# A change to a kernel

A Trainium2 kernel in raw Bass for eight cores. Each change is traced through the code before it is run; then its result is given, and at the end why.

## The inputs

The reference program's inputs, by name, type and shape, before any split over the cores:

~~~text
L0_attn_x: float32 [4, 2048, 2048]
L0_attn_Wq: float32 [2048, 1024]
L0_attn_Wk: float32 [2048, 1024]
L0_attn_Wkg1: float32 [2048, 16]
L0_attn_Wkg2: float32 [16, 1024]
L0_attn_bkg2: float32 [1024]
L0_attn_Wv: float32 [2048, 2048]
L0_attn_Wg: float32 [2048, 2048]
L0_attn_bg: float32 [2048]
L0_attn_Wo: float32 [2048, 2048]
L0_ffn_w_gate: float32 [8192, 2048]
L0_ffn_w_up: float32 [8192, 2048]
L0_ffn_w_down: float32 [2048, 8192]
~~~

## The kernel

This version passes the check below. Parts that the changes do not touch are left out, as marked.

~~~python
import contextlib
import numpy as np
import concourse.bass as bass
import concourse.mybir as mybir
from concourse.bass_utils import run_bass_kernel_spmd
F32 = mybir.dt.float32
BF16 = mybir.dt.bfloat16
FP16 = mybir.dt.float16
FP8 = mybir.dt.float8e4
I8T = mybir.dt.int8
U16 = mybir.dt.uint16
AF = mybir.ActivationFunctionType
OP = mybir.AluOpType
AX = mybir.AxisListType
D = 2048
H = 8
DV = 256
CH = 128
TOK = 1024
NCH = TOK // CH
GA = 512
CPG = GA // CH
# ... lines 23 to 42 left out
class Own:
    def __init__(self, h, sem):
        self.h, self.sem, self.n, self.last, self.met = h, sem, {}, None, {}
    def __call__(self, instr, sem=None):
        sem = self.sem if sem is None else sem
        self.n[sem.name] = self.n.get(sem.name, 0) + 1
# ... lines 49 to 51 left out
    def wait(self):
        if self.last:
            self.h.wait_ge(*self.last)
    def need(self, tok):
        if tok and self.met.get(tok[0].name, 0) < tok[1]:
            self.met[tok[0].name] = tok[1]
            self.h.wait_ge(*tok)
# ... lines 59 to 68 left out
STEPS_GU = gate_up_order()
NGU = len(STEPS_GU)
DN1, DNJ, LAST = NGU + 48, NGU + 96, NGU + 106
NSTEP = NGU + 112
# ... lines 73 to 82 left out
FIRST_C = max(s for s in range(NGU) if 0 in STEPS_GU[s][2]) + 1
LAG = 3
LAST_1 = [FIRST_C - 1 + LAG, NGU - 1 + LAG]
# ... lines 86 to 88 left out
        self.i, self.slot, self.what, self.step = i, i % RING, what, step
# ... lines 90 to 93 left out
class Job:
    def __init__(self, n, what, entry, pos, eng, count, slot, prev):
        self.n, self.what, self.entry, self.pos = n, what, entry, pos
# ... lines 97 to 99 left out
def entry_table():
# ... lines 101 to 105 left out
    def add_job(what, entry, eng, slots):
        count[eng] += 1
        slot = slots[turn[0] % len(slots)]
        turn[0] += 1
        jobs.append(Job(len(jobs), what, entry, entry.i if entry else len(ents) - 1, eng, count[eng],
                        slot, last.get(slot)))
        last[slot] = jobs[-1]
    def add_sum(eng, slots):
        what = next(sums)
        sums_left[what[0]] -= 1
        add_job(what, None, eng, slots)
    def add_early(what, slots):
        first[what] = Early(what)
        add_job(what, None, "t", slots)
        jobs[-1].early, first[what].job = first[what], jobs[-1]
    def add(what, step, slots):
        e = Entry(len(ents), what, step)
        ents.append(e)
        if what in first:
            e.of = first[what]
            e.of.stored = True
        else:
            first[what] = e
            add_job(what, e, "t", slots)
            e.job = jobs[-1]
        return e
    for eng in SUMS_ATT:
# ... lines 133 to 139 stand in the diff
        at_step.append(add((kind, oc), s, slots))
        dma = max(dma, pe - 8.0) + (JOB + COPY * (oc < NS) if new else COPY)
        pe = max(pe, dma - 8.0) + 3.45 * len(grps) + (
            0.45 if LAST_1[0] + LEAD[0] <= s < LAST_1[0] + LEAD[0] + 32 else 0.0)
        dma += 0.4 * len(grps) * (kind == "u") + 0.76 * (LAST_1[0] + 2 <= s < LAST_1[0] + 34)
        n = 0
        while n < len(grps) and s >= NS + 2:
            if sums_left["u"] and (dma + JOB <= pe or sums_left["u"] > FIRST_UP - 6 - s):
                add_sum("a", slots)
                dma += JOB
            elif sums_left["d"] and not sums_left["u"] and dma + JOB <= pe:
                add_sum("a", slots)
                dma += JOB
                sd = s
            elif nd < len(EARLY) and sd and not sums_left["d"] and s > sd + 3 and dma + JOB + COPY <= pe:
                add_early(("d", EARLY[nd]), slots)
                nd += 1
                dma += JOB + COPY
            else:
                break
            n += 1
    for s in range(112):
        at_step.append(add(("d", s % 48 if s < 96 else s - 48), NGU + s, (0, 1, 2, 7)))
    ns, nl, ne = [0] * RING, [0] * RING, [0] * 8
    for j in jobs:
        if j.early:
            ne[j.slot] += 1
            j.early.nstore = ne[j.slot]
    for e in ents:
        if e.stored:
            ns[e.slot] += 1
            e.nstore = ns[e.slot]
        if e.of is not None:
            nl[e.slot] += 1
            e.nload = nl[e.slot]
    return ents, at_step, jobs
ENTS, ENT_AT, JOBS = entry_table()
SUMS, FJOBS = JOBS[:len(SUMS_ATT)], JOBS[len(SUMS_ATT):]
def sums_done(kind, eng):
# ... lines 179 to 185 stand in the diff
def copies_after(step):
    return [e for e in ENTS if e.of is not None and ENTS[e.i - RING].step + 1 == step]
STEP_SUM = [None] + [1 + max(s for s in range(NGU) for j in jobs_of_step(s)
                             if j.eng != "t" and j.what[0] == kind) for kind in "ud"]
for m in (1, 2):
    assert min(s for s in range(NSTEP) for j in jobs_of_step(s)
               if j.what[0] == "gud"[m] and j.eng == "t") > STEP_SUM[m] + 1
class Transform:
    def __init__(self, n, nq, rot, t_had, vfree, afree, base, prep=None, lag=1):
        self.n, self.nq = n, nq
        self.t_stats, self.t_xh, self.t_tr = prep or ([], [], [])
        self.had = [t_had + q for q in range(nq)]
        self.out = [nq + q if q < rot else q - rot for q in range(nq)]
        free = [x for x in range(nq + 4) if x not in self.out]
        free = sorted(free, key=lambda x: (x < nq, x)) if rot < nq else free
        spare, self.M, self.A = free[0], free[1], free[2:4]
        idx, self.pairs = list(self.out), []
        def rec(lo, m):
            nonlocal spare
            if m == 1:
                return
            rec(lo, m // 2)
            rec(lo + m // 2, m // 2)
            for i in range(m // 2):
                a, b = lo + i, lo + m // 2 + i
                sa, sb = idx[a], idx[b]
# ... lines 212 to 215 left out
        self.finals = [x for p in self.pairs if p[4] for x in (p[2], p[1])]
        self.free = [spare, self.M] + self.A
        self.b_hb, self.b_fw, self.b_ab, self.b_mx, self.b_bc, self.b_q = base
        np_, na = len(self.pairs), nq
        self.t_pair, self.t_abs, self.t_max = [None] * np_, [None] * na, [None] * na
        t, ip, ia, im, vb, ab = t_had, 0, 0, 1, 0.0, 0.0
        while im < na:
# ... lines 223 to 226 left out
            while im < na and vb > 0 and self.t_abs[im] is not None and self.t_abs[im] < t:
                self.t_max[im] = t
                im, vb = im + 1, vb - 1.3
            while ia < na and ab > 0:
# ... lines 231 to 233 left out
                if ia >= 2 and self.t_max[max(1, ia - 2)] is None:
                    break
                self.t_abs[ia] = t
                ia, ab = ia + 1, ab - 2.0
            t += 1
        self.t_fold = t
        self.t_col = t + (3 if n else 2)
        self.t_bc = t + (4 if n else 3)
        t = self.t_bc
        self.t_q, self.t_qc = [], []
        vb, ab = vfree(t), afree(t)
        while len(self.t_qc) < nq:
            while len(self.t_q) < nq and vb > 0 and (len(self.t_q) < 4 or
                                                     len(self.t_qc) > len(self.t_q) - 4):
                self.t_q.append(t)
                vb -= 2.4
            while len(self.t_qc) < len(self.t_q) and ab > 0 and self.t_q[len(self.t_qc)] <= t:
                self.t_qc.append(t)
                ab -= 2.0
            t += 1
            vb, ab = vfree(t), afree(t)
        self.t_end = t
class Long:
    def __init__(self, n, last, base):
        nq = 16
        self.n, self.nq, self.idx = n, nq, list(range(nq))
        self.t_stats, self.t_xh, self.t_tr, self.pairs = [], [], [], []
        self.spare, self.M, self.A = nq, nq + 1, [nq + 2, nq + 3]
        self.free = [self.spare, self.M] + self.A
        self.b_bc, self.b_q = base
        self.t_load = last + 2
        self.had = [last + LEAD[n - 2] + q for q in range(2 * nq)]
        self.t_abs = [None] * nq
        self.t_max = [None] + [self.had[2 * j + 1] + 1 for j in range(1, nq)]
        self.t_fold = max(self.t_max[-1], STEP_SUM[2]) + 1
        self.t_col = self.t_fold + (3 if n == 2 else 2)
        self.t_bc = self.t_fold + (5 if n == 2 else 3)
        self.t_q = [self.t_bc + i for i in range(nq)]
        self.t_qc = list(self.t_q)
        t = self.t_qc[-1] + 1
        self.t_end = t
XF = [
# ... lines 276 to 285 stand in the diff
        for g in grps if kind == "u" else ():
            first.setdefault(s + LAG, []).append((g, oc))
            done[g, oc // 4] = s + LAG + 1
    for (g, q), s in sorted(done.items(), key=lambda x: (x[1], x[0])):
        saves.setdefault(s, []).append((g, q))
    u = 48
    for s in range(NSTEP):
        for g, oc in first.get(s, ()):
            unit["first", g, oc] = u
            u += 1
        for x in XF[2:]:
            if s in x.had:
                unit["second", x.n - 2, s - x.had[0]] = u
                u += 2
    return first, saves, unit
FIRST_AT, SAVE_AT, HB = pass_table()
assert XF[0].t_end <= 0 and XF[1].t_end < FIRST_1 and STEP_SUM[1] > XF[1].t_bc + 2
DOWN_FIRST = STEP_SUM[2] + 2 < XF[2].t_col
assert DOWN_FIRST or XF[2].t_bc + 2 < STEP_SUM[2] and STEP_SUM[2] + 2 < NGU
def wo_order(G, u):
    if G:
        return u % 4, u // 4
    return (u // 4, u % 4) if u < 8 else (2 + u % 2, (u - 8) // 2)
RU, B4, n_ru, n_b4 = {}, {}, 0, 0
for d in range(5):
    for c in range(NCH):
        us = [("v", d, c)] + ([("s", d, 0), ("s", d, 1)] if c == 1 else []) if d < 4 else []
# ... lines 313 to 325 left out
def build():
# ... lines 327 to 349 left out
    SEM = lambda name: top.enter_context(nc.semaphore(name))
# ... lines 351 to 358 left out
    rstdo = RA("rstdo", [128, 2 * NCH], F32)
# ... lines 360 to 375 left out
    KB = 1024
    O_X, O_R, O_P0, O_K, O_Q0, O_Q1 = 0, 32 * KB, 64 * KB, 96 * KB, 128 * KB, 144 * KB
    O_W, O_M = 160 * KB, 184 * KB
# ... lines 379 to 382 left out
    x_res = AT("x_res", [128, NCH, D], BF16, O_X)
# ... lines 384 to 394 left out
    xh_pre = AT("xh_pre", [128, NCH, D], BF16, O_K)
    kp = AT("kp", [128, NCH, 1024], BF16, O_Q0)
# ... lines 397 to 409 left out
    dl = AT("dl", [128, H * NCH], F32, O_M + 19 * KB + 512)
    bso = AT("bso", [128, 2 * NCH, 6], F32, O_M + 18 * KB)
    mvo = AT("mvo", [128, 2 * NCH, 2], F32, O_M + 18 * KB + 512)
    idb_t, mask_t = im_t[:, 0:128], im_t[:, 128:256]
    kq = AT("kq", [128, H, NCH, 2, CH], BF16, O_K)
    o_h = AT("o_h", [128, H, NCH, DV], FP16, O_K)
    wq_s = [AT(f"wq_s{i}", [128, 16, 128], BF16, O_Q0 + 4 * KB * i) for i in range(4)]
    gkln = AT("gkln", [128, 1024], FP16, O_Q1)
    gkc = AT("gkc", [128, NCH, CH], F32, O_Q1 + 2 * KB)
    e1 = [AT(f"e1_{i}", [128, 1024], BF16, O_Q1 + (6, 12)[i] * KB) for i in range(2)]
    e3 = [AT(f"e3_{i}", [128, 1024], BF16, O_Q1 + (8, 14)[i] * KB) for i in range(2)]
    rmask = AT("rmask", [128, NCH, CH], FP16, O_Q1 + 10 * KB)
# ... lines 422 to 425 left out
    v_p = AT("v_p", [128, NCH, 2 * DV], BF16, O_M)
# ... lines 427 to 431 left out
    a_t = [AT(f"a_t{c}", [128, D], FP16, O_M + 4 * KB * c) for c in range(CPG)]
# ... lines 433 to 438 left out
    SLOTS = [xT_q + xh, xT_q + xh] + [
        [quad(P2[g], q) for q in range(16)] + [quad(xq[g], q).bitcast(FP16) for q in range(4)]
        for g in range(2)]
    XQ_DST = [[quad(xq[g], q) for q in range(4)] for g in range(2)] + [
        [SLOTS[2 + g][XF[2 + g].idx[q]].bitcast(BF16) for q in range(16)] for g in range(2)]
    y_t = [[SLOTS[2 + g][XF[2 + g].free[c]] for c in range(CPG)] for g in range(2)]
    late = [SLOTS[2][XF[2].idx[q]] for q in range(16)]
# ... lines 446 to 476 left out
    s_av, s_ar, s_x1 = SEM("attn_var"), SEM("attn_rstd"), SEM("x1_ready")
# ... lines 478 to 487 left out
    s_pv, s_pr, s_xh = SEM("prep_var"), SEM("prep_rstd"), SEM("xhat_ready")
    s_hb, s_hbe = SEM("had_bank_done"), SEM("had_bank_evacuated")
# ... lines 490 to 533 left out
    def int8_tile(x, i):
        buf = SLOTS[x.n][x.A[i % 4 // 2]].bitcast(I8T)
# ... lines 536 to 549 left out
    def tensor_program(t):
# ... lines 551 to 636 left out
        for q in range(32):
# ... lines 638 to 644 left out
            for c in range(NCH):
                mm = t.matmul(out=ps[q % 4][:, 0:512], lhsT=xh_pre[:, c, j * 128:(j + 1) * 128],
                              rhs=kp[:, c, half * 512:(half + 1) * 512], start=(c == 0),
                              stop=(c == NCH - 1))
# ... lines 649 to 739 left out
        def o_transposes(h, vh):
# ... lines 741 to 743 left out
            for c in range(NCH):
# ... lines 745 to 771 left out
        for d in range(5):
            e, f = d - 1, d - 2
            for c in range(NCH):
# ... lines 775 to 791 left out
        def wo_part(G, u, js):
            cb, ci = wo_order(G, u)
            for j in js:
                mm = t.matmul(out=ps[u % 4][:, 0:512],
                              lhsT=P_T[G][:, pj(G, j), ci * 128:(ci + 1) * 128],
                              rhs=wo_s[cb][:, j, :], start=(j == 0), stop=(j == 15))
            if js[-1] == 15:
                mm.then_inc(s_wm, 1)
        def wo_unit(G, u):
            if G == 0 and u in (4, 8, 9):
                t.wait_ge(s_wo[wo_order(G, u)[0]], 16)
            t.wait_ge(s_we, 16 * G + u - 3)
            wo_part(G, u, range(16))
# ... lines 805 to 808 left out
        for ci in range(CPG):
            wo_part(0, ci, range(12))
# ... lines 811 to 815 left out
        for ci in range(CPG):
            wo_part(0, ci, range(12, 16))
        def weight_sums(n):
            t.wait_ge(s_sr, n + 1)
            t.wait_ge(s_oe, 4 * NCH) if n == 0 else t.wait_ge(s_bcc, 4 if n == 1 or DOWN_FIRST else 5)
# ... lines 821 to 824 left out
        def prep_transposes(x, c):
            t.wait_ge(s_xh, x.n * CPG + c + 1)
            if x.n == 0 and c == 0:
                t.wait_ge(s_b4e, n_b4)
                t.wait_ge(s_tu, 7 * H)
                t.wait_ge(s_oe, 4 * NCH)
            for half in range(2):
                u = x.n * 24 + 2 * c + half
                if u >= 3:
                    t.wait_ge(s_hbe, u - 2)
# ... lines 835 to 839 left out
        def hadamard_quad(x, q):
            src = SLOTS[x.n][q]
            if q == 0:
                t.wait_ge(s_hbe, x.b_hb)
            for jo in range(4):
                u = x.b_hb + 4 * q + jo
                t.wait_ge(s_hbe, u - 2)
                for j in range(4):
                    neg = bin(j & jo).count("1") % 2
                    mm = t.matmul(out=ps[4 + u % 3][:, 0:512],
                                  lhsT=hpm_t[:, neg * 128:(neg + 1) * 128],
                                  rhs=src[:, j * 512:(j + 1) * 512], start=(j == 0), stop=(j == 3))
                mm.then_inc(s_hb, 1)
        def first_pass(g, oc, k):
            u = HB["first", g, oc]
            t.wait_ge(s_gue, k + 1)
            t.wait_ge(s_hbe, u - 2)
            t.matmul(out=ps[4 + u % 3][:, 0:512], lhsT=hpm_t[:, 0:128], rhs=P2[g][:, oc, :],
                     start=True, stop=True).then_inc(s_hb, 1)
        def second_pass(g, h):
            t.wait_ge(s_hld[h // 4], 16 * (g + 1))
            for i in range(2):
                u = HB["second", g, h] + i
                t.wait_ge(s_hbe, u - 2)
# ... lines 864 to 881 left out
        def beside(step):
            for g, oc in FIRST_AT.get(step, ()):
                first_pass(g, oc, [k for k, gg in UNITS[step - LAG] if gg == g][0])
            for x in XF:
                for c, at in enumerate(x.t_tr):
                    if at == step:
# ... lines 888 to 892 left out
                if step == x.t_col:
                    max_transposes(x)
                if step == x.t_bc:
                    broadcast(x, 0)
                if step == x.t_bc + 1 and x.n < 2:
# ... lines 898 to 903 left out
        def gate_up(step):
            e = ENT_AT[step]
# ... lines 906 to 914 left out
        def down_part(step, g, tok, bank):
            k4 = (step - NGU) % 16
            w = tq[ENT_AT[step].slot][:].rearrange("p j c -> p (j c)")
# ... lines 918 to 924 left out
        def down(step):
            b, k4 = (step - NGU) // 16, (step - NGU) % 16
            wait_tile(ENT_AT[step])
# ... lines 928 to 940 left out
        def down_last():
            for g in range(2):
                for tok in range(CPG):
                    for step in range(LAST, NSTEP):
                        if g == 0 and tok == 0:
                            wait_tile(ENT_AT[step])
                        mm = down_part(step, g, tok, 4 * g + tok)
                    mm.then_inc(s_dnb, 1)
        for step in range(WO0 + 4, 0):
# ... lines 950 to 953 left out
        for step in range(LAST):
# ... lines 955 to 960 left out
    def vector_program(v):
        own = Own(v, own_v)
# ... lines 963 to 967 left out
        def x_stats(n):
            v.wait_ge(s_xin[n % 2], 16 * (n // 2 + 1))
            if n >= 1:
                own.wait()
# ... lines 972 to 974 left out
            own.wait()
# ... lines 976 to 1042 left out
        own.wait()
        own(v.memset(rmask[:, :, 0:1], 0.0))
        own.wait()
# ... lines 1046 to 1053 left out
        for h in range(H):
# ... lines 1055 to 1066 left out
            v.tensor_tensor(out=kq[:, h, :, 0, :], in0=kq[:, h, :, 0, :],
                            in1=e3[h % 2][:].rearrange("p (c f) -> p c f", c=NCH),
# ... lines 1069 to 1074 left out
        def state0(d, i):
            r = RU[("s", d, i)]
            v.wait_ge(s_rm, r + 1)
            own.need(tok_S.get((d % 2, i)))
# ... lines 1079 to 1096 left out
        def state_bf(e, c):
# ... lines 1098 to 1102 left out
            for hh in range(2):
                own.need(tok_T.get((e % 2, hh)))
                src, dst, col = T_s[e % 2][:, hh, :], S_b[n % 2][:, hh, :], 8 * (2 * e + hh) + c - 1
                if c == 0:
                    i = v.tensor_copy(out=dst, in_=src)
                else:
                    i = v.tensor_scalar(out=dst, in0=src, scalar1=dl[:, col:col + 1], scalar2=None,
                                        op0=OP.mult, op1=OP.bypass)
                tok_S[e % 2, hh] = own(i, s_sb)
        def state(e, c):
            v.wait_ge(s_kv, 7 * e + c + 1)
            for hh in range(2):
                own.need(tok_S.get((e % 2, hh)))
# ... lines 1116 to 1126 left out
        def o_aggr(e):
            own.wait()
            if e >= 1:
                v.wait_ge(s_on, e)
            for n in range(2 * NCH):
                own(v.bn_aggr(out=mvo[:, n, :], in_=bso[:, n, :]), s_ov if n == 2 * NCH - 1 else None)
        def o_norm(e, part):
            v.wait_ge(s_or, e + 1)
            for n in range(NCH * part, NCH * part + NCH):
# ... lines 1136 to 1138 left out
                own(i, s_on if n == 2 * NCH - 1 else None)
# ... lines 1140 to 1146 left out
        for d in range(5):
            e, f = d - 1, d - 2
            for c in range(NCH):
# ... lines 1150 to 1154 left out
                    if c == 1:
                        state0(d, 0)
                        state0(d, 1)
                if e >= 0 and c in (0, 2, 4):
                    block(e, c // 2 + 1)
                if d < 4 and c == 6:
                    block(d, 0)
                if f >= 0 and c >= 4:
                    gate_o(2 * f + (c - 4) // 2, c % 2)
                if d < 4 and c == 7:
                    state_bf(d, 0)
                if f >= 0 and c == 0:
                    o_stats(f, 7)
                    o_aggr(f)
                if e >= 0:
                    gates(e, c)
                    if c >= 1:
                        o_stats(e, c - 1)
                if f >= 0 and c in (1, 2):
                    o_norm(f, c - 1)
        o_stats(3, 7)
        o_aggr(3)
        o_norm(3, 0)
        o_norm(3, 1)
        for h in (6, 7):
            gate_o(h, 0)
            gate_o(h, 1)
# ... lines 1182 to 1194 stand in the diff
            v.wait_ge(s_xl[G], 16)
            own.need(tok)
            own(v.tensor_tensor(out=x_res[:, 4 * G + ci, :], in0=x_res[:, 4 * G + ci, :], in1=a[:],
                                op=OP.add), s_x1)
        def weight_sums(n):
            lo = 64 * (n == 1)
            v.wait_ge(s_wab, sums_done("gud"[n], "a"))
            v.wait_ge(s_wav, sums_done("gud"[n], "v"))
            if n:
                v.wait_ge(s_sm, n)
            own(v.tensor_reduce(out=sred[:, 0:1], in_=scol[:, lo:lo + 64], axis=AX.X, op=OP.add), s_sr)
        def weight_scales(n):
            col = slice(n, n + 1)
            v.wait_ge(s_sm, n + 1)
            own(v.tensor_scalar(out=s_col[:, col], in0=ps[7][:, 0:1], scalar1=1.0 / (D * I8),
                                scalar2=EPS, op0=OP.mult, op1=OP.max))
            own.wait()
            own(v.tensor_scalar(out=s127[:, col], in0=s_col[:, col], scalar1=1.0 / 127.0,
                                scalar2=None, op0=OP.mult, op1=OP.bypass))
            own(v.reciprocal(out=is_col[:, col], in_=s_col[:, col]), s_sc2)
        weight_sums(0)
        bank7, max16 = ps[7], psh[7]
        written = [{} for _ in XF]
        scaled = [None] * len(XF)
# ... lines 1219 to 1226 stand in the diff
        def clamp_early(e):
            v.wait_ge(s_wsc, e.job.count)
            v.tensor_scalar(out=early_tile(e), in0=wfb[e.job.slot][:].bitcast(I8T)[:, 0:D],
                            scalar1=1.0, scalar2=-1.0, op0=OP.min, op1=OP.max,
                            saturate=False).then_inc(s_ter, 1)
        def stats(src, c):
            for i in range(4):
                own(v.bn_stats(out=bst[:, c, 6 * i:6 * i + 6], in_=src[:, i * 512:(i + 1) * 512]))
        def aggregate(c, sem=None):
            own.wait()
            own(v.bn_aggr(out=mv[:, c, :], in_=bst[:, c, :]), sem)
        def xhat(x, c):
            v.wait_ge(s_pr, x.n * CPG + c + 1)
            if x.n == 1 and c == 0:
                v.wait_ge(s_xq, 4)
            v.tensor_scalar(out=xh[c], in0=x_res[:, x.n * CPG + c, :], scalar1=mv[:, c, 0:1],
                            scalar2=rstd[:, c:c + 1], op0=OP.subtract,
                            op1=OP.mult).then_inc(s_xh, 1)
        def butterfly(x, p):
            sa, sb, sp, quads, final = x.pairs[p]
            S, w = SLOTS[x.n], written[x.n]
            v.wait_ge(s_hbe, x.b_hb + 4 * (quads + 1))
            for slot in (sa, sb, sp):
                own.need(w.get(slot))
            w[sp] = own(v.tensor_tensor(out=S[sp], in0=S[sa], in1=S[sb], op=OP.add),
                        s_fw if final else None)
            own.need(w[sp])
            w[sb] = own(v.tensor_tensor(out=S[sb], in0=S[sa], in1=S[sb], op=OP.subtract),
                        s_fw if final else None)
            w[sa] = w[sb]
        def max_take(x, j):
            S, w = SLOTS[x.n], written[x.n]
            v.wait_ge(s_ab, x.b_ab + j + 1)
            own.need(w.get(x.M))
            w[x.M] = own(v.tensor_tensor(out=S[x.M], in0=S[x.A[0]] if j == 1 else S[x.M],
# ... lines 1262 to 1273 stand in the diff
            tok = own(v.tensor_tensor(out=S[x.M], in0=S[x.A[0]] if j == 1 else S[x.M],
                                      in1=S[x.A[j % 2]], op=OP.max))
            w[x.M], w[x.A[0]], w[x.A[1]] = tok, tok, tok
        def fold(x):
            m = SLOTS[x.n][x.M]
            own.wait()
            own(v.tensor_tensor(out=m[:, 0:1024], in0=m[:, 0:1024], in1=m[:, 1024:2048], op=OP.max))
            own.wait()
            own(v.tensor_tensor(out=m[:, 0:512], in0=m[:, 0:512], in1=m[:, 512:1024], op=OP.max),
                s_mr)
        def diag(x, i, col):
            d = SLOTS[x.n][x.M if i else x.spare].bitcast(F32)[:, 512:1024]
            own.wait()
            for c in range(CPG):
                own(v.tensor_scalar(out=d[:, c * 128:(c + 1) * 128], in0=idf_t,
                                    scalar1=col[:, c:c + 1], scalar2=None, op0=OP.mult,
                                    op1=OP.bypass), s_dg if c == CPG - 1 else None)
        def columns(x):
            g = x.n % 2
            v.wait_ge(s_mtp, x.n + 1)
            own(v.tensor_reduce(out=amx[:], in_=max16[:, 0:512].rearrange("p (c f) -> p c f", c=CPG),
                                axis=AX.X, op=OP.max))
            own.wait()
            if x.n < 2:
                own(v.tensor_scalar(out=am1[g][:], in0=amx[:], scalar1=CW2 / HS, scalar2=EPS,
                                    op0=OP.mult, op1=OP.max))
                own.wait()
                own(v.reciprocal(out=kcol[:], in_=am1[g][:]))
                own.wait()
# ... lines 1303 to 1308 left out
            else:
                own(v.tensor_tensor(out=amx[:], in0=amx[:], in1=am1[g][:], op=OP.mult))
                own.wait()
                own(v.tensor_scalar(out=gcol[:], in0=amx[:], scalar1=CW8 / HS, scalar2=EPS,
                                    op0=OP.mult, op1=OP.max))
                own.wait()
                own(v.reciprocal(out=kcol[:], in_=gcol[:]))
                own.wait()
                own(v.tensor_tensor(out=kcol[:], in0=kcol[:], in1=am1[g][:], op=OP.mult))
                own.wait()
# ... lines 1319 to 1323 left out
        def bcast_copy(x, i):
            v.wait_ge(s_bc, x.b_bc + i + 1)
            dst = bc_g[x.n][:] if i else SLOTS[x.n][x.spare].bitcast(F32)[:, 0:512]
            tok = own(v.tensor_copy(out=dst, in_=bank7[:, 0:512]), s_bcc)
            if i == 0:
                scaled[x.n] = tok
        def quantise(x, i):
            own.need(scaled[x.n])
            if i >= 4:
                v.wait_ge(s_xq, x.b_q + i - 3)
            S = SLOTS[x.n]
            k = S[x.spare].bitcast(F32)[:, 0:512]
            v.tensor_tensor(out=int8_tile(x, i).rearrange("p (j f) -> p j f", j=4),
                            in0=S[x.idx[i]].rearrange("p (j f) -> p j f", j=4),
# ... lines 1338 to 1340 left out
        def final_stats(g, cb, toks):
            for c in toks:
                v.wait_ge(s_dev, (24 if cb == 3 else g * 12 + 4 * cb) + (4 * g if cb == 3 else 0) + c + 1)
                own(v.bn_stats(out=bsty[g][:, c, 6 * cb:6 * cb + 6],
                               in_=y_t[g][c][:, cb * 512:(cb + 1) * 512]))
                if cb == 3:
                    own.wait()
                    own(v.bn_aggr(out=mvy[g][:, c, :], in_=bsty[g][:, c, :]), s_fv)
        def final_sum(g, c):
            v.wait_ge(s_fr, 4 * g + c + 1)
            tok = own(v.tensor_scalar(out=y_t[g][c], in0=y_t[g][c], scalar1=mvy[g][:, c, 0:1],
                                      scalar2=rstdy[g][:, c:c + 1], op0=OP.subtract, op1=OP.mult))
            v.wait_ge(s_x1l[1 + c], 16) if g else v.wait_ge(s_x1l[0], 16 * CPG)
            if g == 0 and c >= 2:
                v.wait_ge(s_yst[c % 2], 32)
            own.need(tok)
            for h in range(2):
                own(v.tensor_tensor(out=out_t[4 * g + c][h], in0=y_t[g][c][:, h * 1024:(h + 1) * 1024],
                                    in1=x1_t[g][c][:, h * 1024:(h + 1) * 1024], op=OP.add), s_fo)
        def beside(step):
            for x in XF:
                for c, at in enumerate(x.t_stats):
                    if at == step:
                        x1_sum(x.n, c)
                        own.wait()
                        stats(x_res[:, x.n * CPG + c, :], c)
                        aggregate(c, s_pv)
                for c, at in enumerate(x.t_xh):
                    if at == step:
                        xhat(x, c)
                for p in range(len(x.pairs)):
                    if x.t_pair[p] == step:
# ... lines 1373 to 1383 stand in the diff
                        quantise(x, i)
        def maxima(step):
            for x in XF[2:]:
                for i in range(x.nq):
                    if x.t_q[i] == step:
                        quantise(x, i)
# ... lines 1390 to 1396 stand in the diff
                n, P, tok = pending.pop(0)
                v.wait_ge(s_sig, n + 1)
                own.need(tok)
                silu_at[0] = own(v.tensor_tensor(out=P, in0=P, in1=sig_scr[n % 4][:], op=OP.mult), s_sg)
        silu_at, n_gate = [None], [0]
        def gate_up(step):
            kind, oc, _ = STEPS_GU[step]
            if step == FIRST_C:
                v.wait_ge(s_x1s, 16 * NCH)
            if step >= FIRST_C and kind == "g" and oc in (0, 8, 16):
                wait_job(v, [j for j in JOBS if j.slot == 3 + oc // 8][-1])
            if step in (FIRST_UP, NGU - 1):
                silu(0)
            for k, g in UNITS[step]:
                P = P2[g][:, oc, :]
                v.wait_ge(s_gu, k + 1)
                if kind == "g":
                    tok = own(v.tensor_tensor(out=P, in0=ps[k % 4][:, 0:512], in1=bc_g[g][:],
                                              op=OP.mult), s_gue)
                    pending.append((n_gate[0], P, tok))
                    n_gate[0] += 1
                    silu(1)
                else:
                    own.need(silu_at[0])
# ... lines 1421 to 1436 stand in the diff
                if step == STEP_SUM[n] + 1:
                    weight_scales(n)
            if step < NGU:
                gate_up(step)
            maxima(step)
            for j in jobs_of_step(step):
                if j.entry:
                    clamp(j.entry)
                elif j.early:
                    clamp_early(j.early)
            if step < NGU:
                continue
            d = step - NGU - 17
            if d >= 0 and d % 16 == 0:
                final_stats(d // 48, d // 16 % 3, range(CPG))
        for g in range(NG):
            for c in range(CPG):
                final_stats(g, 3, (c,))
                final_sum(g, c)
    def scalar_program(s):
        own = Own(s, own_a)
        s.wait_ge(s_set, 1)
        sums = iter([j for j in SUMS if j.eng == "a"])
        def weight_abs(j):
            job_loaded(s, j)
            w = wfb[j.slot][:]
            s.activation(out=w, in_=w, func=AF.Abs,
# ... lines 1464 to 1467 left out
        def x_rstd(n):
# ... lines 1469 to 1473 left out
            own.wait()
            own(s.activation(out=rstdx[:, n % 2:n % 2 + 1], in_=rstdx[:, n % 2:n % 2 + 1],
                             func=AF.Exp, scale=-0.5), s_lr)
# ... lines 1477 to 1485 left out
        def gate_ln(n, half):
            w = 2 * n + half
            s.wait_ge(s_zm, w + 1)
            own(s.activation(out=ps[6][:, 0:512], in_=ps[6][:, 0:512], func=AF.Exp, scale=-1.0))
            own.wait()
# ... lines 1491 to 1494 left out
        def decay(n, half):
# ... lines 1496 to 1501 left out
            s.activation(out=dec_of(n, half)[:], in_=ps[2 + half][:, 0:512], func=AF.Exp,
                         scale=-1.0 / 16.0, bias=-LN16).then_inc(s_dec, 1)
        own(s.activation(out=rstdx[:, 0:1], in_=cst_t[:, 1:2], func=AF.Ln, bias=EPS))
        own.wait()
# ... lines 1506 to 1548 left out
        def gate_own(h):
# ... lines 1550 to 1554 left out
            for half in range(2):
                own(s.activation(out=ps[4 + half][:, 0:512], in_=ps[4 + half][:, 0:512],
                                 func=AF.Exp, scale=-1.0))
            own.wait()
# ... lines 1559 to 1562 left out
        def decays(h):
# ... lines 1564 to 1567 left out
            own(s.activation(out=e1[h % 2][:], in_=flat, func=AF.Exp, scale=-1.0 / 16.0))
            own(s.activation(out=e3[h % 2][:], in_=flat, func=AF.Exp, scale=1.0 / 16.0, bias=-LN16))
            s.activation(out=dl[:, 8 * h:8 * h + 8], in_=gkc[:, :, CH - 1], func=AF.Exp,
                         scale=-1.0 / 16.0).then_inc(s_e, 1)
# ... lines 1572 to 1594 left out
        def gate_sig(e, n):
            r, h, oc, half = RU[("g", e, n)], 2 * e + n // 4, n // 2 % 2, n % 2
            s.wait_ge(s_rm, r + 1)
            if e == 0 and n == 0:
                s.wait_ge(s_ked, H)
            s.activation(out=P_T[half][:, pj(half, 2 * h + oc), :], in_=ps[r % 3][:, 0:512],
                         func=AF.Sigmoid, bias=bg_c[:, 2 * h + oc:2 * h + oc + 1]
                         ).then_inc(s_sig2, 1)
        def o_rstd(e):
            s.wait_ge(s_ov, e + 1)
            own(s.activation(out=rstdo[:], in_=mvo[:, :, 1], func=AF.Ln, bias=EPS))
            own.wait()
            own(s.activation(out=rstdo[:], in_=rstdo[:], func=AF.Exp, scale=-0.5), s_or)
        for d in range(5):
            e, f = d - 1, d - 2
            for c in range(NCH):
                if e >= 0 and not (d == 4 and c == 7):
                    o_copy(e, c)
                if f >= 0 and c == 1:
                    o_rstd(f)
                if d == 4 and c == 6:
                    o_copy(e, 7)
                if e >= 0:
                    gate_sig(e, c)
                sum_some((1, 2, 1, 1, 1, 2, 1, 0)[c] if 0 < d < 4 else 1 if d == 0 else c < 5)
        o_rstd(3)
        def wo_copy(G, u):
# ... lines 1622 to 1631 stand in the diff
            col = slice(n % 4, n % 4 + 1)
            own(s.activation(out=rstdw[:, col], in_=mvw[:, col, 1], func=AF.Ln, bias=EPS))
            own.wait()
            own(s.activation(out=rstdw[:, col], in_=rstdw[:, col], func=AF.Exp, scale=-0.5), s_ar)
        bank16 = psh[4:7]
        def scale(j):
            job_loaded(s, j)
            m = "gud".index(j.what[0])
            s.wait_ge(s_sc2, m + 1)
            w = wfb[j.slot][:]
            s.activation(out=w.bitcast(I8T)[:, 0:D], in_=w, func=AF.Copy,
                         scale=is_col[:, m:m + 1]).then_inc(s_wsc, 1)
        def final_rstd(g, c):
            s.wait_ge(s_fv, 4 * g + c + 1)
            r, m = (rstd, rstdw)[g][:, c:c + 1], (mv, mvw)[g][:, c, 1:2]
            own(s.activation(out=r, in_=m, func=AF.Ln, bias=EPS))
            own.wait()
            own(s.activation(out=r, in_=r, func=AF.Exp, scale=-0.5), s_fr)
        def evacuate(g, tok, cb, bank):
            s.activation(out=y_t[g][tok][:, cb * 512:(cb + 1) * 512], in_=ps[bank][:, 0:512],
                         func=AF.Copy, scale=deq8[g][:, tok:tok + 1]).then_inc(s_dev, 1)
        def load_copy(e):
            wait_slot(s, e)
            wait_stored(s, e.of)
            s.dma_start(out=tq[e.slot][:].rearrange("p j c -> p (j c)").bitcast(BF16),
                        in_=copy_of(e.what).bitcast(BF16)).then_inc(s_tl[e.slot], 16)
        def prep_rstd(x, c):
            s.wait_ge(s_pv, x.n * CPG + c + 1)
            if x.n:
                s.wait_ge(s_xh, c + 1)
            own(s.activation(out=rstd[:, c:c + 1], in_=mv[:, c, 1:2], func=AF.Ln, bias=EPS))
            own.wait()
            own(s.activation(out=rstd[:, c:c + 1], in_=rstd[:, c:c + 1], func=AF.Exp, scale=-0.5), s_pr)
        def transposed(x, c):
            for half in range(2):
                u = x.n * 24 + 2 * c + half
                s.wait_ge(s_hb, u + 1)
                s.activation(out=P2[1][:, 48 + half * 8:56 + half * 8, c * 128:(c + 1) * 128],
                             in_=bank16[u % 3].rearrange("p (j f) -> p j f", j=8),
                             func=AF.Copy).then_inc(s_hbe, 1)
        def hadamard_out(x, q):
            for jo in range(4):
                u = x.b_hb + 4 * q + jo
                s.wait_ge(s_hb, u + 1)
                s.activation(out=SLOTS[x.n][x.out[q]][:, jo * 512:(jo + 1) * 512],
                             in_=ps[4 + u % 3][:, 0:512], func=AF.Copy).then_inc(s_hbe, 1)
        def first_out(g, oc):
            u = HB["first", g, oc]
            s.wait_ge(s_hb, u + 1)
            s.activation(out=P2[g][:, oc, :], in_=ps[4 + u % 3][:, 0:512],
                         func=AF.Copy).then_inc(s_hbe, 1)
        def second_out(g, h):
            for i in range(2):
                u = HB["second", g, h] + i
                s.wait_ge(s_hb, u + 1)
                s.activation(out=P2[g][:, 2 * h + i, :], in_=ps[4 + u % 3][:, 0:512],
                             func=AF.Copy).then_inc(s_hbe, 1)
        def save_hidden(g, q):
            s.wait_ge(s_hbe, max(HB["first", g, 4 * q + i] for i in range(4)) + 1)
            s.dma_start(out=hid_d[g][q * 512:(q + 1) * 512, :].rearrange("(j p) f -> p j f", p=128),
                        in_=P2[g][:, 4 * q:4 * q + 4, :]).then_inc(s_hst[g], 16)
        def absolute(x, j):
            s.wait_ge(s_fw, x.b_fw + j + 1)
            if j >= 2:
                s.wait_ge(s_mx, x.b_mx + max(1, j - 2))
            s.activation(out=SLOTS[x.n][x.A[j % 2]], in_=SLOTS[x.n][x.finals[j]],
                         func=AF.Abs).then_inc(s_ab, 1)
        def widen(x, i):
            s.wait_ge(s_q8, x.b_q + i + 1)
            s.activation(out=XQ_DST[x.n][i], in_=int8_tile(x, i), func=AF.Copy).then_inc(s_xq, 1)
        def beside_first(step):
            for g, oc in FIRST_AT.get(step, ()):
# ... lines 1704 to 1710 stand in the diff
                        transposed(x, c)
                if step in x.had and x.n < 2:
                    hadamard_out(x, step - x.had[0])
                elif step in x.had:
                    second_out(x.n - 2, step - x.had[0])
            for g, q in SAVE_AT.get(step, ()):
                save_hidden(g, q)
        def beside_last(step):
            for x in XF:
                for j in range(x.nq):
                    if x.t_abs[j] == step:
                        absolute(x, j)
                for i in range(x.nq):
# ... lines 1724 to 1732 stand in the diff
            wo_copy(int(step >= WO1), step - (WO1 if step >= WO1 else WO0))
# ... lines 1734 to 1747 stand in the diff
                        s.wait_ge(s_gue, k + 1)
                        if n_gate >= 4:
                            s.wait_ge(s_sg, n_gate - 3)
                        s.activation(out=sig_scr[n_gate % 4][:], in_=P2[g][:, STEPS_GU[step][1], :],
                                     func=AF.Sigmoid).then_inc(s_sig, 1)
                        n_gate += 1
            elif (step - NGU) % 16 == 15 and step < DNJ:
                b = (step - NGU) // 16
                for tok in range(CPG):
                    s.wait_ge(s_dnb, b * 4 + tok + 1)
                    evacuate(b // 3, tok, b % 3, tok + 4 * (b in (3, 5)))
            beside_last(step)
            for e in copies_after(step):
                load_copy(e)
            for j in jobs_of_step(step):
                if j.early:
                    scale(j)
        for g in range(NG):
            for tok in range(CPG):
                s.wait_ge(s_dnb, 24 + 4 * g + tok + 1)
                evacuate(g, tok, 3, 4 * g + tok)
                final_rstd(g, tok)
    def gpsimd_program(p):
        p.wait_ge(s_kf, 16)
        p.tensor_copy(out=im_t[:], in_=k_f[:, 0:256]).then_inc(s_kc, 1)
        p.tensor_copy(out=wkg1_t[:].rearrange("p j c -> p (j c)"), in_=k_f[:, 512:768]
# ... lines 1774 to 1834 left out
        for c in range(NCH):
            p.wait_ge(s_x1, c + 1)
            p.dma_start(out=x1_d[c * 128:(c + 1) * 128, :], in_=x_res[:, c, :]).then_inc(s_x1s, 16)
        def store_tile(j):
            e = j.entry
# ... lines 1840 to 1847 left out
        def load_hidden(g, o):
            if o < 2:
                p.wait_ge(s_hst[g], 16 * 16)
            else:
                p.wait_ge(s_hbe, HB["second", g, 4 * (o - 2)] + 2)
# ... lines 1853 to 1855 left out
        for step in range(-1, NSTEP):
            for x in XF[2:]:
# ... lines 1858 to 1860 left out
            for j in jobs_of_step(step):
                store_tile(j)
    def sync_program(y):
        def load_x(n):
# ... lines 1865 to 1867 left out
            src = x_pre if n < 8 else x_own
            y.dma_start(out=xin[n % 2][:], in_=src[c * 128:(c + 1) * 128, :]
                        ).then_inc(s_xin[n % 2], 16)
        src = {"g": wgt, "u": wut, "d": wdt}
        seen = set()
        def load_job(j):
# ... lines 1874 to 1877 left out
            if j.slot not in seen and 3 <= j.slot < 7:
                y.wait_ge(s_x1s, 16 * NCH)
# ... lines 1880 to 1885 left out
            y.dma_start(out=wfb[j.slot][:], in_=src[kind][i * 128:(i + 1) * 128, :]
# ... lines 1887 to 1935 left out
        y.wait_ge(s_x1s, 16 * NCH)
# ... lines 1937 to 1963 left out
    after = (jj > ii).astype(np.float32)
# ... lines 1965 to 2015 left out
~~~

## The check

Each version is built for the chip and then run in the instruction-level simulator with its race detector on. The run must end, and the outputs must be finite and agree with the reference within bounds. A version can fail by a data race, a semaphore race, a deadlock, NaN or inf, wrong values, a read of memory that it has not written, or a refusal by the build. The simulator fills memory that was never written with NaN and refuses most reads of bytes that still belong to an earlier tile.

## Change 1, to the kernel above

~~~diff
--- before.py
+++ after.py
@@ -133,7 +133,7 @@
         add_sum(eng, (0, 1, 2))
     pe, dma, nd, sd = 0.0, 0.0, 0, None
     for s, (kind, oc, grps) in enumerate(STEPS_GU):
-        slots = (0, 1, 2, 3, 4, 5) if 5 <= s < FIRST_C - 2 else (0, 1, 2)
+        slots = (0, 1, 2, 3, 4, 5) if 10 <= s < FIRST_C - 2 else (0, 1, 2)
         if FIRST_C - 2 <= s < FIRST_C + 24:
             slots = (0, 1, 2, 4, 5) if s < FIRST_C + 8 else (0, 1, 2, 5)
         new = (kind, oc) not in first
@@ -179,7 +179,7 @@
     return max([j.count for j in JOBS if j.eng == eng != "t" and
                 "gud".index(j.what[0]) <= "gud".index(kind)], default=0)
 def upto(step):
-    return ENT_AT[min(step + (3 if step >= 10 else 2), NSTEP - 1)].i + 1
+    return ENT_AT[min(max(step + 3, min(step + 5, 12)), NSTEP - 1)].i + 1
 def jobs_of_step(step):
     lo = upto(step - 1) if step > -1 else 0
     return [j for j in FJOBS if lo <= j.pos < upto(step)]
@@ -276,10 +276,17 @@
     Transform(0, 4, 4, -13, lambda t: 9.0, lambda t: 9.0, (8, 0, 0, 0, 0, 0),
               ([-22 + 2 * c for c in range(4)], [-21 + 2 * c for c in range(4)],
                [-20 + 2 * c for c in range(4)]), 0),
-    Transform(1, 4, 4, 5, lambda t: 2.0, lambda t: 1.7, (32, 4, 4, 3, 2, 4),
-              ([-12, -8, -4, 0], [-1, -1, 1, 2], [1, 2, 3, 4])),
+    Transform(1, 4, 4, 6, lambda t: 2.0, lambda t: 1.7, (32, 4, 0, 0, 2, 4),
+              ([-12, -3, -2, 0], [1, 1, 2, 3], [2, 3, 4, 5])),
     Long(2, LAST_1[0], (4, 8)),
     Long(3, LAST_1[1], (5, 24))]
+x0 = XF[0]
+x0.t_abs, x0.t_max, x0.t_fold, x0.t_col, x0.t_bc = [None] * 4, [None, -10, -10, -10], -9, -5, -4
+x0.t_q, x0.t_qc = [-7] * 4, [-4, -3, -2, -1]
+VCOL, VBC = [x.t_col for x in XF], [x.t_bc for x in XF]
+VCOL[0], VBC[0] = -8, -7
+FIRST_SCALE = {-11: [0], -10: [1], -7: [2], -6: [3], -1: [4]}
+FIRST_CLAMP = {-9: [1], -6: [2, 3], -1: [4]}
 def pass_table():
     first, saves, unit, done = {}, {}, {}, {}
     for s, (kind, oc, grps) in enumerate(STEPS_GU):
@@ -1182,13 +1189,13 @@
         def wo_stats(G, u):
             cb, ci = wo_order(G, u)
             v.wait_ge(s_we, 16 * G + u + 1)
-            a = a_t[ci % 2 if G else ci]
+            a = a_t[ci]
             own(v.bn_stats(out=bstw[:, ci, 6 * cb:6 * cb + 6], in_=a[:, cb * 512:(cb + 1) * 512]))
             if cb == 3:
                 own.wait()
                 own(v.bn_aggr(out=mvw[:, ci, :], in_=bstw[:, ci, :]), s_av)
         def x1_sum(G, ci):
-            a = a_t[ci % 2 if G else ci]
+            a = a_t[ci]
             v.wait_ge(s_ar, 4 * G + ci + 1)
             tok = own(v.tensor_scalar(out=a[:], in0=a[:], scalar1=mvw[:, ci, 0:1],
                                       scalar2=rstdw[:, ci:ci + 1], op0=OP.subtract, op1=OP.mult))
@@ -1219,8 +1226,8 @@
         def clamp(e):
             v.wait_ge(s_wsc, e.job.count)
             wait_slot(v, e)
-            if e.i == 2:
-                v.wait_ge(s_x1, NCH)
+            if e.i in (2, 4):
+                v.wait_ge(s_x1, CPG + e.i // 2)
             v.tensor_scalar(out=tq[e.slot][:].rearrange("p j c -> p (j c)"),
                             in0=wfb[e.job.slot][:].bitcast(I8T)[:, 0:D], scalar1=1.0, scalar2=-1.0,
                             op0=OP.min, op1=OP.max, saturate=False).then_inc(s_ter, 1)
@@ -1262,12 +1269,14 @@
                                          in1=S[x.A[j % 2]], op=OP.max), s_mx)
         def magnitude(x, j):
             S, w = SLOTS[x.n], written[x.n]
-            v.wait_ge(s_hbe, HB["second", x.n - 2, 2 * j + 1] + 2)
+            if x.n >= 2:
+                v.wait_ge(s_hbe, HB["second", x.n - 2, 2 * j + 1] + 2)
             own.need(w.get(x.M))
             for i in ((0, 1) if j == 1 else (j,)):
-                A = x.A[i % 2]
+                A, src = x.A[i % 2], x.finals[i] if x.n < 2 else i
                 own.need(w.get(A))
-                w[A] = own(v.tensor_scalar(out=S[A].bitcast(U16), in0=S[i].bitcast(U16),
+                own.need(w.get(src))
+                w[A] = own(v.tensor_scalar(out=S[A].bitcast(U16), in0=S[src].bitcast(U16),
                                            scalar1=0x7fff, scalar2=None, op0=OP.bitwise_and,
                                            op1=OP.bypass))
             own.need(w[A])
@@ -1373,11 +1382,11 @@
                         butterfly(x, p)
                 if step == x.t_fold:
                     fold(x)
-                if step == x.t_col:
+                if step == VCOL[x.n]:
                     columns(x)
-                if step == x.t_bc:
+                if step == VBC[x.n]:
                     bcast_copy(x, 0)
-                if step == x.t_bc + 1 and x.n < 2:
+                if step == x.t_bc + 1 and x.n == 1:
                     bcast_copy(x, 1)
                 for i in range(x.nq):
                     if x.t_q[i] == step and x.n < 2:
@@ -1390,7 +1399,7 @@
             for x in XF:
                 for j in range(1, x.nq):
                     if x.t_max[j] == step:
-                        (max_take if x.n < 2 else magnitude)(x, j)
+                        (max_take if x.n == 1 else magnitude)(x, j)
         pending = []
         def silu(keep):
             while len(pending) > keep:
@@ -1421,16 +1430,20 @@
                     own(v.scalar_tensor_tensor(out=P, in0=ps[k % 4][:, 0:512], scalar=s127[:, 1:2],
                                                in1=P, op0=OP.mult, op1=OP.mult), s_gue)
         for step in range(WO0, 0):
+            if step == -10:
+                clamp(jobs_of_step(-1)[0].entry)
             beside(step)
             maxima(step)
             if step == WO0 + 7:
                 weight_scales(0)
-            if step == -7:
-                for j in jobs_of_step(-1):
-                    clamp(j.entry)
+            for i in FIRST_CLAMP.get(step, ()):
+                clamp(jobs_of_step(-1)[i].entry)
             wo_stats(int(step >= WO1), step - (WO1 if step >= WO1 else WO0))
         for step in range(NSTEP):
             beside(step)
+            if step == 0:
+                bcast_copy(XF[0], 1)
+                own.wait()
             for n in (1, 2):
                 if step == STEP_SUM[n]:
                     weight_sums(n)
@@ -1622,10 +1635,10 @@
             cb, ci = wo_order(G, u)
             s.wait_ge(s_wm, 16 * G + u + 1)
             if G and cb == 0:
-                s.wait_ge(s_x1, (1, 2, CPG + 1, CPG + 2)[ci])
-            s.activation(out=a_t[ci % 2 if G else ci][:, cb * 512:(cb + 1) * 512],
+                s.wait_ge(s_x1, ci + 1)
+            s.activation(out=a_t[ci][:, cb * 512:(cb + 1) * 512],
                          in_=ps[u % 4][:, 0:512], func=AF.Copy).then_inc(s_we, 1)
-            if cb == 3:
+            if cb == 3 and (G == 0 or ci == 0):
                 wo_rstd(4 * G + ci)
         def wo_rstd(n):
             s.wait_ge(s_av, n + 1)
@@ -1704,7 +1717,7 @@
                 first_out(g, oc)
             for x in XF:
                 for c, at in enumerate(x.t_stats):
-                    if at + 1 == step:
+                    if step == (0 if x.n and c else at + 1) and (x.n, c) != (1, 3):
                         prep_rstd(x, c)
                 for c, at in enumerate(x.t_tr):
                     if at == step:
@@ -1724,9 +1737,6 @@
                     if x.t_qc[i] == step:
                         widen(x, i)
         for step in range(WO0, 0):
-            if step == -7:
-                for j in jobs_of_step(-1):
-                    scale(j)
             beside_first(step)
             if step == -12:
                 sum_some(1)
@@ -1734,14 +1744,23 @@
             if step < -13 and step % 2:
                 sum_some(1)
             beside_last(step)
+            for i in FIRST_SCALE.get(step, ()):
+                scale(jobs_of_step(-1)[i])
+            if step in (-6, -1):
+                wo_rstd(4 + (1 if step == -6 else 2))
         n_gate = 0
         for step in range(NSTEP):
+            if step == 0:
+                wo_rstd(4 + 3)
             beside_first(step)
             for j in jobs_of_step(step):
                 if j.entry:
                     scale(j)
                 elif j.eng == "a":
                     weight_abs(j)
+            if step == 0:
+                prep_rstd(XF[1], 3)
+                s.wait_ge(s_x1, 7)
             if step < NGU:
                 if STEPS_GU[step][0] == "g":
                     for k, g in UNITS[step]:
~~~

### Trace

1. Hunks in order.
 - `entry_table`: slots 3 to 5 of `wfb` open at s=10 instead of s=5.
 - `upto`: a deeper lookahead up to step 9.
 - `XF`: transform 1 moves later and its `b_ab`, `b_mx` become 0. Transform 0 gets hand-set times, and `VCOL`, `VBC`, `FIRST_SCALE`, `FIRST_CLAMP` are new.
 - Vector `wo_stats`, `x1_sum`: `a_t[ci]` for both groups.
 - `clamp`: waits on `s_x1` for entries 2 and 4.
 - `magnitude`: extended to transform 0.
 - Vector loops: `columns`, `bcast_copy` and clamps at new steps; copy 1 of transform 0 at step 0.
 - Scalar: `wo_copy` waits, `wo_rstd` placement, `prep_rstd` placement, the scale steps, and a wait for `s_x1` 7.

2. Lookahead. `upto(-1)` is `ENT_AT[max(2, min(4,12))].i+1`, the entry of step 4, so jobs 0 to 4 belong to step -1 if these steps have distinct tiles. The tables index `[0]` to `[4]`, which matches. `upto(0)` ends at step 5, `upto(7)` at step 12, `upto(8)` and `upto(9)` also at 12, and `upto(10)` at 13, equal to the old step+3. The function never decreases, so no job is lost or doubled.

3. Slots. For s below 10 the jobs cycle over three `wfb` slots, so job 3 reuses job 0's, job 4 job 1's, job 5 job 2's. Slots 3 to 6 wait on `s_x1s` of 16*NCH at first use. With the old bound, job 5 would be scaled at scalar step 0, before `prep_rstd(XF[1], 3)`, and, if its turn gave it one of slots 3 to 5, behind a load needing every x1 row. The bound of 10 places that first load at a job handled about step 7, after `x1_sum(1,3)` at step 0. The other sync lines that order loads are not printed.

4. Is there a cycle among scale, clamp and load? Scalar scales 0 at -11, 1 at -10, 2 at -7, 3 at -6, 4 at -1. Vector clamps 0 at -10, 1 at -9, 2 and 3 at -6, 4 at -1. Job 3 needs its slot freed by clamp 0 (-10), job 4 by clamp 1 (-9), job 5 by clamp 2 (-6). Each clamp waits `s_wsc >= e.job.count`, counts 1 to 5 in the same order as the scales. No scale waits on a later clamp.

5. `a_t` with four tiles. G=1 has cb=u%4, ci=u//4; assuming WO1=-16, ci 0 fills at -16..-13, ci 1 at -12..-9, ci 2 at -8..-5, ci 3 at -4..-1. `s.wait_ge(s_x1, ci + 1)` holds each until group 0's sum has consumed the tile, and those sums are at -22 to -16. Group 1's sums run at -12, -3, -2 and 0.

6. Do the tiles written early overlap `a_t`? Their address lines are not printed. A `tq` tile is 2 KiB by `wfb...[:, 0:D]` in one byte, so two fill one 4 KiB `a_t`. Entry 2 waits 5 (tile `a_t[0]` consumed), entry 4 waits 6 (`a_t[1]`); entries 3 and 5 follow in order on the vector queue. Entry 6 comes at step 1, after `x1_sum(1,3)` and its `own.wait()`. Entry 2's wait is met at -12, before -6; entry 4's at -3, before -1. Entries 0 and 1 rest on unprinted addresses.

7. The `s_ar` chain. `wo_rstd(4)` stays inside `wo_copy` at -13. `wo_rstd(5)` at -6 needs `s_av` 6, produced at vector -9. `wo_rstd(6)` at -1 needs 7, produced at -5. `wo_rstd(7)` at step 0 needs 8, produced at vector -1. Vector waits 6 at -3, 7 at -2, 8 at 0. At -2 vector stands until scalar ends step -1; can scalar get there? It needs `s_wm` 32, the load of job 4, and `s_q8` 4. Tensor's unit 15 needs `s_we` 28, supplied by scalar itself; the quantises were at -7. None needs vector past -2.

8. Transform 0's columns. Vector at -8 waits `s_mtp` 1, but tensor issues `max_transposes` at `x.t_col` = -5. Deadlock? Tensor through -5 runs units up to 11, which need `s_we` 24: scalar through -9. Scalar's waits up to there include `s_pv` 5 (vector -12), loads, and Hadamard banks, and none needs vector past -12. The fold at -9 supplies `s_mr`. Then vector -7 waits `s_bc` 1 from tensor step -4; unit 12 at most needs `s_we` 25, scalar step -8, whose wait is `s_x1` 3. Tensor can run ahead, so both waits are met.

9. Magnitude for transform 0. Hadamard quads finish at -10, and `maxima(-10)` follows `beside(-10)`. The pair schedule is partly left out; lag is 0 and the budget is 9.0, so the last pairs fit at -10. Each source has `own.need(w.get(src))`, with `w[sp]`, `w[sb]` set by `butterfly`. The free slots A held tensor inputs; the butterflies' `s_hbe` wait for quad 3 shows those matmuls finished. The final `max` carries no `s_mx`, and no `absolute` runs since `t_abs` is None. So counts for transform 1 start at 0, as base `(32, 4, 0, 0, 2, 4)` says. The 16-bit AND is SBUF to SBUF on VectorE, where the Trainium skill's raw-bit mode states logical ops are exact.

10. Copy 1 of transform 0 at step 0. Bank 7 is filled by tensor at -3 after copy 0. Its next writer is either transform 1's max transpose, needing `s_mr` 2 from a later vector fold, or weight sums at `STEP_SUM[1] + 1`, asserted later still. The copy precedes `gate_up(0)`, and the added `own.wait()` covers the read of `bc_g[0]`. It also follows `x1_sum(1,3)` and its `own.wait()`, so an overlap with `a_t[3]` would be ordered.

11. Shared slots: transforms 0 and 1 use the same `SLOTS`. `xhat(1,0)` at step 1 waits `s_xq` 4, after every widen, and the copy of step 0 waited `s_bc` 2, so tensor has finished reading the diagonal. Transposes at 2 to 5 follow `s_xh`, and Hadamard starts at 6 after them; units 24 to 31 then 32 remain contiguous.

12. `prep_rstd` order: (1,0) at -11, (1,1) and (1,2) at 0, (1,3) after the jobs. `s_pr` therefore rises 5, 6, 7, 8, the values `xhat` waits for. `s_pv` 8 comes from vector's `beside(0)`, which precedes the gate work, so scalar does not block it. The following `s_x1` 7 is already met and orders `sig_scr` writes after `a_t[2]`.

13. Weighing: no fault follows from the printed lines. The riskiest access is the early `tq` write against the group-1 `a_t` tiles, closed for entries 2 to 5 by `v.wait_ge(s_x1, CPG + e.i // 2)`. What remains is unprinted layout for entries 0 and 1, the pair times and the sync order; a race or a hang would be the likely form. The forecast is a pass.

Verdict before the run: it passes the check (chance of passing: 74 in 100).

### Result

The version passed the check. It also gave the right result on a Trainium2 chip.

## Why change 1 passed

A near version failed with a data race:

~~~text
RaceCondition: Single-core race (core 0)
READ(bc_g0_66) without proper synchronization with prior op WRITE(bc_g0_66) which is DVE instruction #784, but this READ is only synchronized with DVE instructions through #782.
Prior Instruction I-13775 : DVE TensorCopy out=[dt.float32@bc_g0_66_set:[[512, 128], [1, 512]]] in=[dt.float32@ps7_set:[[512, 128], [1, 512]]]  update:S[bcast_copied]++1
Current Instruction I-13777 : DVE TensorTensor out=[dt.float16@P2_0_43_set:[[32768, 128], [1, 512]]] in=[dt.float32@ps0_set:[[512, 128], [1, 512]], dt.float32@bc_g0_66_set:[[512, 128], [1, 512]]] op=AluOpType.mult  update:S[gu_evacuated]++1
~~~

From that version to this one:

~~~diff
--- before.py
+++ after.py
@@ -1444,4 +1444,5 @@
             if step == 0:
                 bcast_copy(XF[0], 1)
+                own.wait()
             for n in (1, 2):
                 if step == STEP_SUM[n]:
~~~

The easiest place to break is the `bc_g[0]` copy. The change moves `bcast_copy(XF[0], 1)` out of `beside`, where it ran at `x.t_bc + 1`, to vector step 0 after `beside(0)`, a few lines above `gate_up(0)`. A gate unit of group 0 there reads `in1=bc_g[g][:]` after only `v.wait_ge(s_gu, k + 1)`, which orders it behind the tensor engine and not behind vector's own write. `scaled[x.n]` is set only for copy 0, so no `own.need` names copy 1. The added `own.wait()` waits for the last own instruction, the copy itself.

The near version differs by that line alone. Its message names the pair: TensorCopy I-13775 writes `bc_g0_66`, and TensorTensor I-13777 reads it while synchronized with DVE only through #782, though the copy is #784. In the kernel before the change, the copy came inside `beside` at `x.t_bc + 1`, and at the latest the `own.wait()` after `x1_sum(1, 3)` in `beside(0)` stood between it and the first gate.

The deciding rule is the VectorE page's: program order and the DRAIN do not make a same-engine read-after-write safe. The message agrees. Whether the near version returns stale bytes on a chip is not run; this version also gave the right result there.

The trace in hindsight. The forecast was right. Step 10 decided it: "the added `own.wait()` covers the read of `bc_g[0]`" is the line whose absence the near run reports. Recounted and holding: `upto` in step 2, the `s_ar` and `s_av` counts in step 7, `s_we` 24 and 25 in step 8, and units 24 to 31 in step 11.

Step 3's "about step 7" is a guess: entry 10, the first with six slots, falls in `jobs_of_step(5)`, since `upto(5)` reaches it, and the slot depends on an unprinted turn. Still after step 0, so the conclusion stands. The claim that job 5 would sit behind the x1 rows under the old bound rests on the same unprinted turn, because slots 0 to 2 carry no such wait.

Steps 6 and 12 guess address overlaps; step 8 uses the left-out tensor loop, and step 9 left-out pair times. The pass shows only that none of these hid a fault that the check reports. Step 13 ranks the `tq` write riskiest and does not mention the copy.

To carry over. When a change moves a vector write to just before a vector read of the same buffer, check for a wait on the completion of that write or of a later vector compute instruction, or for an explicit drain between the two. Program order does not supply this, nor does a wait on another engine's semaphore unless its increment comes behind a wait for that write or for a later vector compute instruction or drain.
